# A change to a kernel

A Trainium2 kernel in raw Bass. Each change is traced through the code before it is run; then its result is given, and at the end why.

## The inputs

From the reference program:

~~~python
kernel_name = 'mk_decoder_preln_d1_seqx_r8_9a05ab'
~~~

The reference program's inputs, by name, type and shape:

~~~text
x: float32 [4, 256, 256]
ctx_512: float32 [4, 256, 64]
L0_attn_Wq: float32 [256, 1024]
L0_attn_Wk: float32 [256, 2048]
L0_attn_Wv: float32 [256, 2048]
L0_attn_Wb: float32 [256, 16]
L0_attn_Wa: float32 [256, 8]
L0_attn_A_log: float32 [8]
L0_attn_dt_bias: float32 [8]
L0_attn_conv_q_w: float32 [1024, 1, 4]
L0_attn_conv_k_w: float32 [2048, 1, 4]
L0_attn_conv_v_w: float32 [2048, 1, 4]
L0_attn_Wg: float32 [256, 1024]
L0_attn_norm_w: float32 [128]
L0_attn_Wo: float32 [1024, 256]
L0_xattn_Wq: float32 [64, 64]
L0_xattn_Wk: float32 [64, 64]
L0_xattn_gamma_raw: float32 []
L0_ffn_gate_w: float32 [8, 256]
L0_ffn_base_gate_up: float32 [256, 1408]
L0_ffn_base_down: float32 [704, 256]
L0_ffn_expert_gate_up: float32 [8, 256, 1408]
L0_ffn_expert_down: float32 [8, 704, 256]
~~~

## The kernel

This version passes the check below. Parts that the changes do not touch are left out, as marked.

~~~python
from contextlib import ExitStack
import numpy as np
import concourse.bass as bass
from concourse import mybir
F32 = mybir.dt.float32
ALU = mybir.AluOpType
ACT = mybir.ActivationFunctionType
P = 128
BATCH, SEQ, HID = 4, 256, 256
T = BATCH * SEQ
KT_H = HID // P
TT_N = T // P
HEADS, DH = 8, 128
STEPS = 64
CH = SEQ // STEPS
MU = 2 * STEPS
BC = BATCH * CH
# ... lines 18 to 20 left out
CONV = 4
EPS = 1e-5
CTX = 64
# ... lines 24 to 30 stand in the diff
def mask_table():
    j = np.arange(P)[:, None]
# ... lines 33 to 50 left out
    out["tiles"] = np.broadcast_to(np.arange(SLOT_TILES), (P, SLOT_TILES))
# ... lines 52 to 60 left out
def some(v):
    return not isinstance(v, int) or v > 0
class Head:
    def __init__(self, h, par, use):
        self.h, self.par, self.use = h, par, use
def run_heads(step):
    head = lambda h: Head(h, h % 2, h // 2) if 0 <= h < HEADS else None
    for s in range(HEADS + 3):
        step(head(s), head(s - 1), head(s - 2), head(s - 3))
def number(A, B, C, E):
    return A.h if A else B.h + 1 if B else C.h + 2 if C else E.h + 3
def four(kind):
# ... lines 73 to 96 stand in the diff
    return [] if step < 2 else [step - 2] if step < HEADS else [HEADS - 2, HEADS - 1] if step == HEADS else []
def order_table():
# ... lines 99 to 111 left out
def attention(nc, ctx, t, dram):
    sb, sem = t["sb"], t["sem"]
    masks, gam, gwT = t["masks"], t["gam"], t["gwT"]
    def mask(name, first=0, rows=P):
# ... lines 116 to 131 left out
    scal = sb("scal", [P, HEADS, 4, BC])
    cw = sb("cw", [P, HEADS, 5, CONV])
    normw = sb("normw", [P, 1])
    wbuf = [sb(f"wbuf{i}", [P, KT_H, 5, DH]) for i in range(2)]
    wo = [sb(f"wo{i}", [P, HID]) for i in range(2)]
    wg = [sb(f"wg{i}", [P, KT_H, DH]) for i in range(2)]
    cwh = [sb(f"cwh{i}", [P, 5, CONV]) for i in range(2)]
# ... lines 139 to 141 left out
    vtok = [sb(f"vtok{i}", [P, BATCH, CH, DH]) for i in range(2)]
    mq = [sb(f"mq{i}", [P, BATCH, CH, STEPS]) for i in range(2)]
    gate = [sb(f"gate{i}", [P, T]) for i in range(2)]
    R = sb("R", [P, BATCH, DH])
    U = R
    S = sb("S", [P, BATCH, DH])
# ... lines 148 to 151 left out
    kend = sb("kend", [P, BATCH, CH - 1, DH])
# ... lines 153 to 167 left out
    g_cols, g_rows = g_sums[:, 0, :, :], g_sums[:, 1, :, :].rearrange("p h n -> p (h n)")
# ... lines 169 to 179 left out
    bankA, bankB, bankN, bankC = t["banks"][0:2], t["banks"][2:5], t["banks"][5], t["banks"][6:8]
# ... lines 181 to 191 left out
    zero = oT[:, 0, :]
    zero_done, slots_zeroed = sem("zero_done"), sem("slots_zeroed")
# ... lines 194 to 196 left out
    mix_in = sem("mix_in")
# ... lines 198 to 215 left out
    ctx_in = sem("ctx_in")
# ... lines 217 to 226 left out
    scal_done = sem("scal_done")
# ... lines 228 to 234 left out
    proj_done = sem("proj_done")
    evac_done = sem("evac_done")
    conv_step = sem("conv_step")
    silu_done = sem("silu_done")
# ... lines 239 to 241 left out
    cols_done = sem("cols_done")
# ... lines 243 to 288 left out
    og_step = sem("og_step")
    acc_done = sem("acc_done")
# ... lines 291 to 296 stand in the diff
    def raise_once(eng, who):
        for n in raised[who]:
            eng.sem_inc(n, 1)
    left = {"pair": qk_used, "kend": kend_done, "vtok": vtok_done, "p32": p32_done, "t32": t32_done, "x32": x32_done,
            "p64": p64_done, "t64": tt_done, "out": acc_done, "gate": gate_done}
# ... lines 302 to 308 left out
    def head_weights(i, h):
        w, j = (("Wq", 0), ("Wk", 0), ("Wk", 1), ("Wv", 0), ("Wv", 1))[i]
        return dram[w].rearrange("(k p) (j h n) -> p k j h n", p=P, n=DH, h=HEADS)[:, :, j, h, :]
# ... lines 312 to 315 left out
    def sync_program(sp):
        x_rows = dram["x"].rearrange("b s d -> (b s) d").rearrange("(n p) d -> p n d", p=P)
        for i in range(4):
            sp.dma_start(acc[:, 2 * i:2 * i + 2, :], x_rows[:, 2 * i:2 * i + 2, :]).then_inc(x_in[i], 16)
        sp.dma_start(wab[:, :, 0:16], dram["Wb"].rearrange("(k p) n -> p k n", p=P)).then_inc(small_in, 16)
        sp.dma_start(wab[:, :, 16:24], dram["Wa"].rearrange("(k p) n -> p k n", p=P)).then_inc(small_in, 16)
        sp.dma_start(rows[:, 0, :], dram["A_log"].rearrange("(a n) -> a n", a=1).to_broadcast([P, HEADS])).then_inc(small_in, 16)
        sp.dma_start(rows[:, 1, :], dram["dt_bias"].rearrange("(a n) -> a n", a=1).to_broadcast([P, HEADS])).then_inc(small_in, 16)
        for i, (w, j) in enumerate((("cq", 0), ("ck", 0), ("ck", 1), ("cv", 0), ("cv", 1))):
            src = dram[w].rearrange("(j h p) a k -> j p h (a k)", p=P, h=HEADS)[j]
            sp.dma_start(cw[:, :, i, :], src).then_inc(small_in, 16)
        sp.dma_start(normw[:, :], dram["norm_w"].rearrange("(p a) -> p a", a=1)).then_inc(small_in, 16)
        sp.dma_start(ctok.rearrange("p (n d) -> p n d", d=CTX),
                     dram["ctx"].rearrange("b s d -> (b s) d").rearrange("(n p) d -> p n d", p=P)).then_inc(ctx_in, 16)
        sp.dma_start(wqk[:, 0:CTX], dram["Wcq"]).then_inc(ctx_in, 16)
# ... lines 331 to 341 stand in the diff
                sp.wait_ge(topk_step, 2 * ROUNDS * (n - 1))
            sp.dma_start(simw[n % 2][:, :], dram["sim"][n]).then_inc(sim_in[n % 2], 16)
        def tiles_out():
            for i in range(4):
                sp.wait_ge(ctx_used, 8 + i)
                sp.dma_start(dram["sim"][2 * i:2 * i + 2].rearrange("n p m -> p n m"),
# ... lines 348 to 357 stand in the diff
        def gather(B):
            for u in range(2):
# ... lines 360 to 379 left out
        def scatter(B):
# ... lines 381 to 385 left out
            for q in (0, 2, 1, 3):
                rows_ = slice(q * NB, (q + 1) * NB)
                sp.dma_start(TT[B.par][rows_, :, :, rows_].rearrange("p b c n -> p (b c) n"),
                             back[q]).then_inc(tt_odd if q % 2 else tt_in, 16)
        def step(A, B, C, E):
            s = number(A, B, C, E)
            if B:
                gather(B)
            if s == 1:
# ... lines 395 to 400 stand in the diff
                sp.wait_ge(at_done, 8 * HEADS)
                sp.wait_ge(qk_used, 8 * HEADS)
# ... lines 403 to 409 stand in the diff
                    sp.wait_ge(b_mm, ORDER["gate", A.h - 2, 1] + 1)
                sp.dma_start(wg[A.par][:, :, :], dram["Wg"].rearrange("(k p) (h n) -> h p k n", p=P, n=DH)[A.h]).then_inc(wg_in[A.par], 16)
            if C:
                if C.h >= 2:
                    sp.wait_ge(b_mm, ORDER["out", C.h - 2, 3] + 1)
                sp.dma_start(wo[C.par][:, :], dram["Wo"].rearrange("(h p) n -> h p n", p=P)[C.h]).then_inc(wo_in[C.par], 16)
            if s == 0:
# ... lines 417 to 419 left out
                sp.wait_ge(rows_out, 32)
                difference_rows(0)
# ... lines 422 to 432 stand in the diff
    PROJ = [1, 2, 0, 3, 4]
    def context_products(pe, first, end):
# ... lines 435 to 440 stand in the diff
                pe.wait_ge(ctx_used, i - 1)
# ... lines 442 to 458 left out
    def context_copies(act, first, end):
        dst = [hT[:, 0:512], hT[:, 512:T], wqkT, qcT[:, 0:512], qcT[:, 512:T], kcT[:, 0:512], kcT[:, 512:T]] \
            + [simout[:, i * 512:(i + 1) * 512] for i in range(4)]
        for i, d in list(enumerate(dst))[first:end]:
            act.wait_ge(ctx_mm, i + 1)
            rows_, cols = d.shape[0], d.shape[1]
            nc.scalar.activation(d, bankC[i % 2][0:rows_, 0:cols], ACT.Copy).then_inc(ctx_used, 1)
    def tensor_program(pe):
# ... lines 467 to 484 left out
        def scalar_products():
            pe.wait_ge(g_done, 1)
            gf = g_sb[:, :, :].rearrange("p h n -> p (h n)")
            for i in range(2):
                half_ = slice(i * STEPS, (i + 1) * STEPS)
                mm(bankC[i][0:HEADS * BC // 2, 256:256 + STEPS], gf[half_, :],
                          mask("upto", i * STEPS, STEPS), start=True, stop=True)
            pe.wait_ge(beta_done, 1)
            for k in range(4):
                for i in range(2):
                    half_ = slice(i * STEPS, (i + 1) * STEPS)
                    out = bankC[i][:, k * 64:(k + 1) * 64]
                    if k < 3:
                        last = mm(out, mask(("cum", "rest", "ones")[k], i * STEPS, STEPS), gf[half_, :], start=True, stop=True)
                    else:
                        for j, m in enumerate(("even", "odd")):
                            last = mm(out, mask(m, i * STEPS, STEPS), beta_sb[half_, j, :, :].rearrange("p h n -> p (h n)"),
                                      start=j == 0, stop=j == 1)
# ... lines 503 to 514 stand in the diff
            last.then_inc(proj_done, 1)
        def gates(B, i, bank):
            if i == 0:
                pe.wait_ge(wg_in[B.par], 16 * (B.use + 1))
            for kt in range(KT_H):
                last = mm(bank[:, :], wg[B.par][:, kt, :], xnT[:, kt, i * 512:(i + 1) * 512], start=kt == 0, stop=kt == 1)
            return last
        def norm(A, i):
            pe.wait_ge(sq_done, 6 * A.h + i + 1)
            if i == 0 and A.h >= 3:
                pe.wait_ge(osums_turned, A.h - 2)
            elif i == 0 and A.h:
                pe.wait_ge(sums_done, 6 * A.h)
            elif i == 0:
                pe.wait_ge(sp_step, 1)
            if i == 4:
                pe.wait_ge(sums_done, 6 * A.h + 4)
            at = i % 4 * P
            for q in range(4):
                last = mm(bankN[32 * q:32 * q + 32, at:at + P], ones[:, 0:32],
                          sq[i % 2].rearrange("p (c t) -> p c t", t=P)[:, :, 32 * q:32 * q + 32], start=True, stop=True)
            last.then_inc(norm_mm, 1)
        def item(kind, n, X):
            h, par, bank = X.h, X.par, bankB[bank_of(kind, X.h, n)]
            bank_free(pe, kind, h, n)
            if kind == "gate":
                gates(X, n, bank).then_inc(b_mm, 1)
                return
            if kind == "out":
                out_proj(X, n, bank).then_inc(b_mm, 1)
# ... lines 545 to 552 stand in the diff
                    out = bank[:, c * P:(c + 1) * P]
                    if kind == "pair":
                        last = mm(bank[:, c * (MU + STEPS):(c + 1) * (MU + STEPS)], kraw[:, 2 * n + c, :], kq[:, 2 * n + c, :], start=True, stop=True)
                    elif kind == "kend":
# ... lines 557 to 562 left out
            if kind == "p32":
                pe.wait_ge(at_done, 8 * h + 4 * n + 4)
                pe.wait_ge(x1_done, 2 * h + 2)
            elif kind == "t32":
# ... lines 567 to 644 left out
        def mix_turn(n):
            pe.wait_ge(am_done, 2 * (n // 2) + 2)
            if n < 2:
                pe.wait_ge(conv_step, 30 * HEADS)
# ... lines 649 to 651 left out
                last = nc.tensor.transpose(bankA[n % 2][:, k * P:(k + 1) * P], t["am"][:, n // 2 * 2 + k, (n % 2) * P:(n % 2 + 1) * P], ident)
            last.then_inc(am_turned, 1)
        def out_proj(E, n, bank):
            if n == 0:
                pe.wait_ge(wo_in[E.par], 16 * (E.use + 1))
# ... lines 657 to 661 left out
        def step(A, B, C, E):
# ... lines 663 to 672 left out
            for slot in range(12):
                if C:
                    scan(C, slot)
                if s == 0 and slot == SCALARS_AT:
# ... lines 677 to 682 left out
                if A and 6 <= slot < 10:
# ... lines 684 to 695 stand in the diff
    def scalar_program(act):
        a = nc.scalar.activation
# ... lines 698 to 704 stand in the diff
        a(lnv[:, :], mv[:, :, 1], ACT.Ln, bias=eps).then_inc(lnv_done, 1)
        act.wait_ge(lnv_done, 1)
        a(rstd[:, :], lnv[:, :], ACT.Exp, scale=-0.5).then_inc(rstd_done, 1)
        for n in range(4):
            act.wait_ge(xnt_mm, n + 1)
            a(xnT[:, :, 2 * n * P:(2 * n + 2) * P].rearrange("p k (m c) -> p m k c", m=2),
              (bankB + [bankN])[n][:, :].rearrange("p (m k c) -> p m k c", m=2, k=2), ACT.Copy).then_inc(xnt_done, 1)
        n1, n2 = BC // 2 * HEADS, BC // 2 * HEADS * 2
        def gate_values():
            act.wait_ge(z_mm, 1)
            act.wait_ge(small_in, 160)
            a(zs[:, :, :], bankN[:, 0:BC // 2 * 24].rearrange("p (n c) -> p n c", c=24), ACT.Copy).then_inc(sp_step, 1)
# ... lines 717 to 722 left out
        def scalar_values():
            act.wait_ge(scal_mm, 1)
            for i in range(2):
# ... lines 726 to 747 stand in the diff
                item_done(act, "pair", A.h - 1, 7)
                act.wait_ge(kt_copied, 4 * A.h)
            if p == 4 and some(A.h):
                act.wait_ge(qe_done, 2 * A.h)
            if p == 6 and A.h:
                item_done(act, "vtok", A.h - 1, 3)
            dst = {0: kraw, 1: kraw, 2: qraw, 3: vraw, 4: vraw}[p // 2]
            src, chunks, j = y[half][:, :, :].rearrange("p b t -> p (b t)"), slice(half * 8, half * 8 + 8), (0, 1, 0, 0, 1)[p // 2]
            if p // 2 == 2:
                out = qraw[:, chunks, :]
            elif p // 2 < 2:
                out = kraw[:, chunks, :].rearrange("p m (t j) -> p m t j", j=2)[:, :, :, j]
            else:
                out = dst[:, :].rearrange("p (t j) -> p t j", j=2)[:, half * 512:(half + 1) * 512, j]
            if p // 2 <= 2:
                src = src.rearrange("p (m t) -> p m t", t=STEPS)
            a(out, src, ACT.Silu).then_inc(silu_done, 1)
        def gates(B, i, bank):
# ... lines 766 to 773 stand in the diff
            act.wait_ge(at_done, 8 * B.h + 8)
            for q in range(BLOCKS // 2, BLOCKS):
                block_out(act, 1, q).then_inc(a_out, 16)
        def pair_decays(A):
            act.wait_ge(dr_step, 2 * A.h + 2)
            if A.h:
                act.wait_ge(qk_used, 8 * A.h)
            a(dm[:, :, :], dr[:, :, :], ACT.Exp).then_inc(dm_done, 1)
        def square(A, i):
            if i >= 2:
# ... lines 784 to 790 stand in the diff
            act.wait_ge(o_done, 4 * C.h + 4)
# ... lines 792 to 794 left out
        def sigmoids():
# ... lines 796 to 799 left out
            act.wait_ge(mix_in, 48)
            a(gam[:, 1:2], gam[:, 0:1], ACT.Sigmoid).then_inc(gam_done, 1)
            a(t["am"], t["simb"], ACT.Sigmoid, scale=1.0 / 16).then_inc(sig_done, 1)
            act.wait_ge(gam_done, 3)
            act.wait_ge(sig_done, 1)
            a(t["am"], t["am"], ACT.Copy, scale=gam[:, 2:3]).then_inc(sig_done, 1)
# ... lines 806 to 812 stand in the diff
                a(kT[B.par][:, b, :, :], kraw[:, b * CH:(b + 1) * CH, :], ACT.Copy).then_inc(kt_copied, 1)
        def item(kind, n, B):
            if kind not in ("vtok", "p32", "t32", "x32", "p64", "t64", "kend", "gate"):
# ... lines 816 to 818 left out
            if kind == "kend":
# ... lines 820 to 823 left out
                for b in range(BATCH):
                    at = b * CH + n
                    last = a(kend[:, b, n, :], bank[:, b * P:(b + 1) * P], ACT.Copy, scale=sh[B.par][:, 1, at:at + 1])
# ... lines 827 to 845 left out
            if kind == "p32":
                a(P32[32:64, ms, :], tiles32[32:64, :, :], ACT.Copy)
                a(P32[96:128, ms, :], tiles32[96:128, :, :], ACT.Copy).then_inc(p32_done, 1)
            elif kind == "t32":
                a(tt[0:32, ms, 32:64], tiles32[0:32, :, :], ACT.Copy)
                a(tt[64:96, ms, 96:128], tiles32[64:96, :, :], ACT.Copy).then_inc(t32_done, 1)
            elif kind == "x32":
                a(XP[0:64, ms, :], full[0:64, :, :], ACT.Copy).then_inc(x32_done, 1)
            elif kind == "p64":
                a(XP[64:128, ms, :], full[64:128, :, :], ACT.Copy).then_inc(p64_done, 1)
            else:
                a(tt[0:64, ms, 64:128], full[0:64, :, :], ACT.Copy).then_inc(tt_done, 1)
        def scan(C, slot):
            c, ph = slot // 3, slot % 3
            if ph == 2:
                act.wait_ge(o_mm, 4 * C.h + c + 2)
                if c == 0:
                    if C.h == 0:
                        act.wait_ge(slots_zeroed, 16 * SLOT_TILES)
                    act.wait_ge(og_step, C.h + 1)
                    act.wait_ge(osq_done, C.h + 1)
                a(oT[:, :, c * STEPS:(c + 1) * STEPS], bankC[1][:, 0:BATCH * STEPS].rearrange("p (b t) -> p b t", b=BATCH),
                  ACT.Copy).then_inc(o_done, 1)
        def step(A, B, C, E):
# ... lines 870 to 874 left out
                            item(kind, n, stages[stage])
# ... lines 876 to 881 stand in the diff
                gather(B)
            for slot in range(12):
                if A and s not in EXP_AT and slot == 0:
                    pair_decays(A)
# ... lines 886 to 888 left out
                    gate_values()
# ... lines 890 to 908 stand in the diff
            fill(LAST)
        run_heads(step)
    def vector_program(dve):
# ... lines 912 to 921 left out
        for n in range(TT_N):
            v.tensor_scalar(xn[:, n, :], acc[:, n, :], mv[:, n, 0:1], rstd[:, n:n + 1], ALU.subtract, ALU.mult).then_inc(xn_done, 1)
# ... lines 924 to 931 left out
        def gate_ends():
# ... lines 933 to 936 left out
            v.scalar_tensor_tensor(out=g_sb[:, :, :].rearrange("p h n -> p n h"), in0=za, scalar=-1.0,
                                   in1=eA[:, :].rearrange("p (a h) -> p a h", a=1).to_broadcast([P, BC // 2, HEADS]), op0=ALU.mult,
                                   op1=ALU.mult).then_inc(g_done, 1)
            v.tensor_scalar(zt[:, 2, 0:n2], zt[:, 2, 0:n2], 1.0, 0.5, ALU.add, ALU.mult).then_inc(sp_step, 1)
# ... lines 941 to 946 left out
        def conv(A, p, taps):
            cb = PROJ[p // 2]
# ... lines 949 to 957 stand in the diff
            w = simw[n % 2][:, :]
            for k in range(first, end):
                if k == 0:
                    dve.wait_ge(sim_in[n % 2], 16 * (n // 2 + 1))
                if some(2 * ROUNDS * n + k):
                    dve.wait_ge(topk_step, 2 * ROUNDS * n + k)
                if k == 2 * ROUNDS - 1:
                    at = (TOPK - 1) % 8
                    ins = v.tensor_copy(thr[:, n:n + 1], m8[:, at:at + 1])
                elif k % 2 == 0:
                    ins = v.max(out=m8[:, :], in_=w)
                else:
                    ins = v.match_replace(out=w, in_to_replace=m8[:, :], in_values=w, imm_value=-3.0e38)
                ins.then_inc(topk_step, 1)
        def norm_sum(A, i):
# ... lines 973 to 985 left out
            else:
                v.tensor_scalar(qn[:, A.h, :], got, 1e-24, DH * EPS, ALU.max, ALU.mult).then_inc(sums_done, 2)
        def fold_beta(A):
            if some(A.h):
# ... lines 990 to 996 stand in the diff
                                   op1=ALU.mult).then_inc(beta_step, 1)
            dve.wait_ge(beta_step, 3 * A.h + 2)
            v.tensor_tensor(beta_n[:, :], beta_n[:, :], scal[:, :, 3, :][:, A.h, :], ALU.mult).then_inc(beta_step, 1)
        def item(kind, n, B):
            if kind not in ("pair", "out"):
# ... lines 1002 to 1007 left out
            b, cs = n // 2, slice(n % 2 * 2, n % 2 * 2 + 2)
# ... lines 1009 to 1011 left out
            v.tensor_tensor(aT[:, b, cs, :].rearrange("p c (t j) -> p c t j", j=2), both[:, :, 0:MU].rearrange("p c (t j) -> p c t j", j=2),
                            dx[:, 2 * n:2 * n + 2, :].rearrange("p c (n a) -> p c n a", a=1).to_broadcast([P, 2, STEPS, 2]),
                            ALU.mult).then_inc(at_done, 1)
            if n == 0 and B.h >= 2:
                dve.wait_ge(o_mm, 4 * (B.h - 1) + 1)
            v.tensor_tensor(mq[B.par][:, b, cs, :], both[:, :, MU:MU + STEPS], dm[:, 2 * n:2 * n + 2, :], ALU.mult).then_inc(qk_used, 1)
# ... lines 1018 to 1025 left out
        def scan(C, slot):
            c, ph = slot // 3, slot % 3
            h, par = C.h, C.par
            if ph == 0 and c > 0:
                if some(3 * h + c):
                    dve.wait_ge(ks_mm, 3 * h + c)
                for b in range(BATCH):
                    v.scalar_tensor_tensor(out=R[:, b, :], in0=bankC[0][:, b * P:(b + 1) * P],
                                           scalar=sh[par][:, 0, b * CH + c:b * CH + c + 1], in1=vtok[par][:, b, c, :],
                                           op0=ALU.mult, op1=ALU.add).then_inc(r_done, 1)
            if ph == 1:
# ... lines 1037 to 1040 left out
                v.tensor_tensor(U[:, :, :], bankC[1][:, :].rearrange("p (b n) -> p b n", b=BATCH),
                                sh[par][:, 3, :].rearrange("p (b c a) -> p b c a", b=BATCH, a=1)[:, :, c, :].to_broadcast([P, BATCH, DH]),
                                ALU.mult).then_inc(u_done, 1)
            if ph == 2 and c < CH - 1:
                dve.wait_ge(s_mm, 3 * h + c + 1)
                for b in range(BATCH):
                    if c == 0:
                        v.tensor_copy(S[:, b, :], bankC[0][:, b * P:(b + 1) * P]).then_inc(s_done, 1)
                    else:
                        v.scalar_tensor_tensor(out=S[:, b, :], in0=S[:, b, :], scalar=sh[par][:, 2, b * CH + c:b * CH + c + 1],
                                               in1=bankC[0][:, b * P:(b + 1) * P], op0=ALU.mult, op1=ALU.add).then_inc(s_done, 1)
        def gamma_parts():
            dve.wait_ge(gam_done, 1)
            v.tensor_scalar(gam[:, 2:3], gam[:, 1:2], 0.5, None, ALU.mult).then_inc(gam_done, 1)
            v.tensor_scalar(gam[:, 3:4], gam[:, 1:2], -1.0, 1.0, ALU.mult, ALU.add).then_inc(gam_done, 1)
        def mix_mask(n):
            if n == 0:
                dve.wait_ge(sig_done, 2)
            dve.wait_ge(topk_step, 2 * ROUNDS * (n + 1))
            v.scalar_tensor_tensor(out=t["am"][:, n, :], in0=t["simb"][:, n, :], scalar=thr[:, n:n + 1], in1=t["am"][:, n, :],
                                   op0=ALU.is_ge, op1=ALU.mult).then_inc(am_done, 1)
        def mix_add(n):
            dve.wait_ge(am_turned, n + 1)
            dve.wait_ge(am_done, n + 1)
            v.tensor_tensor(t["simb"][:, n, :], t["am"][:, n, :], bankA[n % 2][:, 0:SEQ], ALU.add).then_inc(mix_done, 1)
        def out_gate(C):
            dve.wait_ge(osq_done, C.h + 2)
            v.scalar_tensor_tensor(out=og[:, :], in0=oT[:, :, :].rearrange("p b t -> p (b t)"), scalar=normw[:, 0:1],
                                   in1=gate[C.par][:, :], op0=ALU.mult, op1=ALU.mult).then_inc(og_step, 1)
        def out_rms(E):
# ... lines 1071 to 1074 left out
            v.scalar_tensor_tensor(out=factor[:, :], in0=turned[:, 0:2 * P].rearrange("p (n r) -> p n r", r=32)[:, :, 0], scalar=1.0 / DH, in1=qn[:, E.h, :],
                                   op0=ALU.mult, op1=ALU.add).then_inc(osums_done, 1)
# ... lines 1077 to 1084 left out
        def step(A, B, C, E):
# ... lines 1086 to 1094 left out
            s, tiles = number(A, B, C, E), tiles_of(number(A, B, C, E))
            for slot in range(12):
                if s == 0 and slot == 0:
# ... lines 1098 to 1119 stand in the diff
                    mix_add(slot - 3)
                if B and slot == 9:
# ... lines 1122 to 1124 left out
                    fold_beta(A)
                if A and slot == 11:
# ... lines 1127 to 1132 stand in the diff
        run_heads(step)
    def gpsimd_program(pool):
        g = nc.gpsimd
# ... lines 1136 to 1147 stand in the diff
            if some(4 * A.h):
                pool.wait_ge(vtok_done, 4 * A.h)
            g.tensor_tensor(kn[:, :], ksum[:, :], half.to_broadcast([P, BC]), ALU.pow).then_inc(kn_done, 1)
# ... lines 1151 to 1153 left out
        def differences(h):
            pool.wait_ge(dr_in, 32 * (h + 1))
            if h == 0:
                pool.wait_ge(cols_done, 2)
            g.tensor_tensor(dr[:, :, :], dr[:, :, :], g_cols[:, h, :].rearrange("p (n a) -> p n a", a=1).to_broadcast([P, BC, STEPS]),
# ... lines 1159 to 1162 left out
        def fold_beta(A):
# ... lines 1164 to 1168 left out
            g.tensor_tensor(dx[:, :, :], dm[:, :, :], minus_beta[:, :].rearrange("p (n a) -> p n a", a=1).to_broadcast([P, BC, STEPS]),
                            ALU.mult).then_inc(fold_done, 1)
        def scalars(A):
            h = A.h
            if not isinstance(h, int) or h >= 2:
# ... lines 1174 to 1176 left out
            g.tensor_copy(sh[A.par][:, 0:3, :].rearrange("p a k -> p (a k)"),
                          scal[:, :, 0:3, :].rearrange("p h a k -> p h (a k)")[:, h, :])
# ... lines 1179 to 1185 stand in the diff
                        if some(4 * (A.h - 1)):
                            pool.wait_ge(o_mm, 4 * (A.h - 1) + 1)
                g.tensor_tensor(qE[A.par][:, 2 * i:2 * i + 2, :, :].rearrange("p b c t -> p (b c) t"), qraw[:, i * 8:(i + 1) * 8, :],
                                ex[:, i * 8:(i + 1) * 8, :], ALU.mult).then_inc(qe_done, 1)
# ... lines 1190 to 1207 left out
        def invert(B):
            n = 3 + 2 * (NB - 1) - 1
            pool.wait_ge(blk_in, 32 * (B.h + 1))
            for j in range(NB - 1):
# ... lines 1212 to 1214 left out
                g.tensor_tensor(step_term, inv[:, 0:r, j:j + 1].to_broadcast([P, r, k]), blk[:, j:j + 1, j + 1:].to_broadcast([P, r, k]),
                                ALU.mult).then_inc(inv_step, 1)
                pool.wait_ge(inv_step, n * B.h + 2 * j + 4)
                g.tensor_tensor(inv[:, 0:r, j + 1:], inv[:, 0:r, j + 1:], step_term, ALU.add).then_inc(inv_done if j == NB - 2 else inv_step, 1)
        def step(A, B, C, E):
# ... lines 1220 to 1228 stand in the diff
            if E:
                out_rms(E)
# ... lines 1231 to 1244 stand in the diff
    return {"sync": sync_program, "pe": tensor_program, "act": scalar_program, "dve": vector_program, "pool": gpsimd_program}
FF = 704
# ... lines 1247 to 1252 left out
def feed_forward(nc, t, dram):
    sb, sem, acc, thr = t["sb"], t["sem"], t["acc"], t["thr"]
# ... lines 1255 to 1257 left out
    masks, gam, gwT = t["masks"], t["gam"], t["gwT"]
# ... lines 1259 to 1264 left out
    tile_no, filled = (masks[:, MASK_AT[n][0]:MASK_AT[n][0] + MASK_AT[n][1]] for n in ("tiles", "filled"))
# ... lines 1266 to 1280 left out
    slot = sb("f_slot", [P, 2, TT_N], mybir.dt.uint32)
    expf = sb("f_expf", [P, SLOT_TILES])
    expi = sb("f_expi", [P, SLOT_TILES], mybir.dt.int32)
    xg = [sb(f"f_xg{i}", [P, HID]) for i in range(2)]
    xgT = [sb(f"f_xgT{i}", [P, KT_H, P]) for i in range(2)]
    yb = [sb(f"f_yb{i}", [P, HID]) for i in range(2)]
    back = [sb(f"f_back{i}", [P, HID]) for i in range(4)]
    x2T = sb("f_x2T", [P, KT_H, T])
# ... lines 1289 to 1291 left out
    wgu = sb("f_wgu", [P, WAYS, KT_H, 2 * FF])
    wdn = sb("f_wdn", [P, WAYS, FT, HID])
    last_w = wgu[:, WAYS - 1, :, :].rearrange("p k n -> p (k n)")
# ... lines 1295 to 1301 stand in the diff
    f_x2 = sem("f_x2")
    f_ln2 = sem("f_ln2")
# ... lines 1304 to 1337 left out
    def sync_program(sp):
        free(sp)
        def fetch(m, par, use):
            if not isinstance(m, int) or m >= 2:
                sp.wait_ge(f_at_mm, 2 * (m + BASE_FIRST) - 6)
            sp.dma_start(xg[par][:, :], dram["slots_x"][m]).then_inc(xg_in[par], 16)
# ... lines 1344 to 1364 left out
        def store(m, par):
            sp.wait_ge(f_y, m + 1)
            sp.dma_start(dram["slots_y"][m], yb[par][:, :]).then_inc(y_out[par], 16)
        for par in range(2):
# ... lines 1369 to 1377 left out
        for n in range(TT_N):
# ... lines 1379 to 1381 left out
            sp.dma_start(dram["out"].rearrange("b s d -> (b s) d")[n * P:(n + 1) * P], acc[:, n, :]).then_inc(f_out, 16)
        sp.wait_ge(f_out, 16 * TT_N)
    def tensor_program(pe):
# ... lines 1385 to 1421 left out
        def turn_job(job, par, e, products, turn=None):
# ... lines 1423 to 1452 left out
        first = base(0, 0)
# ... lines 1454 to 1477 left out
    def scalar_program(act):
# ... lines 1479 to 1505 left out
        def silu(job, half):
            act.wait_ge(f_gu_mm, 4 * job + 2 * half + 1)
            if some(job):
                act.wait_ge(f_act, 2 * job - 1 + half)
            a(sg[:, half, :], gu[2 * half][:, 0:FFH], ACT.Silu).then_inc(f_silu, 1)
        def copy_t(job, par, turn=None):
# ... lines 1512 to 1522 left out
        def turn_job(job, par, turn=None):
# ... lines 1524 to 1536 left out
    def vector_program(dve):
# ... lines 1538 to 1545 left out
        def moments(i, g):
            tiles = range(g * TT_N // 2, (g + 1) * TT_N // 2)
# ... lines 1548 to 1609 left out
        def place():
# ... lines 1611 to 1617 left out
            counts, tiles, ends, begin = (start[:, i, :] for i in range(4))
# ... lines 1619 to 1710 left out
def build(nc, dram):
    with ExitStack() as ctx:
        t = {}
        t["sem"] = lambda name: ctx.enter_context(nc.semaphore(name))
        t["banks"] = [ctx.enter_context(nc.psum_tensor(f"bank{i}", [P, 512], F32)) for i in range(8)]
# ... lines 1716 to 1753 left out
def kernel(**inputs):
# ... lines 1755 to 1759 left out
    arrays, dram = {}, {}
    for short, name in NAMES.items():
# ... lines 1762 to 1765 left out
        dram[short] = nc.dram_tensor(f"in_{short}", a.shape, _mybir.dt.from_np(a.dtype), kind="ExternalInput").ap()
    table = _np.concatenate([MASKS[k] for k in MASKS], axis=1)
    arrays["in_masks"] = table
    dram["masks"] = nc.dram_tensor("in_masks", table.shape, F32, kind="ExternalInput").ap()
    dram["sim"] = nc.dram_tensor("similarities", (TT_N, P, SEQ), F32, kind="Internal").ap()
    dram["slots_x"] = nc.dram_tensor("slots_x", (SLOT_TILES, P, HID), F32, kind="Internal").ap()
    dram["slots_y"] = nc.dram_tensor("slots_y", (JOBS, P, HID), F32, kind="Internal").ap()
    dram["out"] = nc.dram_tensor("out_0", (BATCH, SEQ, HID), F32, kind="ExternalOutput").ap()
# ... lines 1774 to 1776 left out
~~~

## The check

Each version is built for the chip and then run in the instruction-level simulator with its race detector on. The run must end, and the outputs must be finite and agree with the reference within bounds. A version can fail by a data race, a semaphore race, a deadlock, NaN or inf, wrong values, a read of memory that it has not written, or a refusal by the build. The simulator fills memory that was never written with NaN and refuses most reads of bytes that still belong to an earlier tile. The race detector takes semaphore waits and drains, with what follows from them, as order. Queue order serves between TensorE's matmuls and transposes, except in the row-tile case below; on another engine it does not order a compute instruction's write after an earlier compute instruction's read, whatever the distance. It also counts as data races, when nothing orders them, two engines on one PSUM bank and 32-partition quadrant, reads included; two matmuls from different row tiles of one tiling mode into one bank and quadrant; and two Pool instructions in which different Q7 cores both read or both write the same 16 partitions, the cores being counted from each operand's start partition. A wait on an engine's compute instruction covers its earlier compute instructions. Most reads of SBUF or PSUM bytes last written under another tensor's name are refused, padding included.

## Change 1, to the kernel above

~~~diff
--- before.py
+++ after.py
@@ -24,7 +24,6 @@
 TOPK = int(SEQ * 0.3)
 ROUNDS = -(-TOPK // 8)
 LN_EXP = "natural_log_exp_and_others"
-K_PROJ = 10
 EXPERTS = 8
 JOBS = 2 * T // P + EXPERTS - 1
 SLOT_TILES = JOBS + JOBS % 2
@@ -73,24 +72,33 @@
     return [(kind, b) for b in range(BATCH)]
 FIRST, BLOCKS_64, LAST = "first", "blocks of 64", "last"
 FILL = {FIRST: {"B": [("pair", n) for n in range(BC // 2)]},
-        1: {"E": [("out", 0)], "B": [("vtok", 0)]},
-        2: {"B": [("vtok", 1)]},
-        3: {"B": [("vtok", 2)]},
-        4: {"E": [("out", 1)], "B": [("gate", 0)]},
-        5: {"B": [("vtok", 3)]},
+        1: {"E": [("out", 0)]},
+        3: {"B": [("gate", 0)]},
+        4: {"E": [("out", 1)]},
+        5: {"B": [("gate", 1)]},
         6: {"B": [("kend", 0)]},
         7: {"E": [("out", 2)]},
         8: {"B": [("kend", 1)]},
-        9: {"B": [("kend", 2), ("gate", 1)]},
-        10: {"B": [("p32", 0), ("p32", 1)], "E": [("out", 3)]},
-        11: {"B": [("t32", 0), ("t32", 1)]},
+        9: {"B": [("kend", 2), ("vtok", 0), ("vtok", 1)]},
+        10: {"B": [("p32", 0), ("p32", 1), ("vtok", 2)], "E": [("out", 3)]},
+        11: {"B": [("t32", 0), ("t32", 1), ("vtok", 3)]},
         BLOCKS_64: {"B": [("x32", 0), ("x32", 1)]},
         LAST: {"B": [("p64", 0), ("p64", 1), ("t64", 0), ("t64", 1)]}}
 PLACES = [FIRST] + list(range(12)) + [BLOCKS_64, LAST]
 LAG = {"A": 0, "B": 1, "C": 2, "E": 3}
 B_BANKS = 3
-SCALARS_AT = 3
-EXP_AT = {0: 7, 1: 2}
+SCALARS_AT = 2
+EXP_AT = {0: 11, 1: 8}
+def projection(slot, A, B):
+    X, p = (A, slot) if slot < 4 else (B, slot + 2) if slot < 8 else (A, slot - 4)
+    return (X, p) if X else None
+def projection_table():
+    out = []
+    run_heads(lambda A, B, C, E: out.extend(projection(slot, A, B) for slot in range(10)))
+    return {(x[0].h, x[1]): i for i, x in enumerate(x for x in out if x)}
+PROJECTION = projection_table()
+def nth(h, p):
+    return PROJECTION[h, p] + 1
 def items_at(place):
     return FILL.get(place, {}).items()
 def tiles_of(step):
@@ -291,6 +299,7 @@
     t["acc_done"] = acc_done
     sim_in = [sim_in0, sim_in1]
     w_in = [w_in0, w_in1]
+    wv_in = [sem(f"wv_in{i}") for i in range(2)]
     wo_in = [wo_in0, wo_in1]
     wg_in = [sem(f"wg_in{i}") for i in range(2)]
     raised = {"pe": [o_mm, oss_mm, u_mm], "dve": [acc_done, og_step], "act": [osq_done]}
@@ -331,11 +340,16 @@
         sp.dma_start(wqk[:, CTX:2 * CTX], dram["Wck"]).then_inc(ctx_in, 16)
         sp.dma_start(gam[:, 0:1], dram["gamma"].rearrange("(a n) -> a n", a=1).to_broadcast([P, 1])).then_inc(mix_in, 16)
         def weights(h):
-            for i in range(5):
+            for i in range(3):
                 sp.dma_start(wbuf[h % 2][:, :, i, :], head_weights(i, h)).then_inc(w_in[h % 2], 16)
+        def value_weights(h):
+            if h >= 2:
+                sp.wait_ge(proj_done, nth(h - 2, 9))
+            for i in range(3, 5):
+                sp.dma_start(wbuf[h % 2][:, :, i, :], head_weights(i, h)).then_inc(wv_in[h % 2], 16)
         def loads(h):
             if h >= 2:
-                sp.wait_ge(proj_done, K_PROJ * (h - 1))
+                sp.wait_ge(proj_done, nth(h - 2, 5))
             weights(h)
         def tile_in(n):
             if n >= 2:
@@ -348,10 +362,10 @@
                              simout[:, i * 512:(i + 1) * 512].rearrange("p (n m) -> p n m", n=2)).then_inc(sim_out, 16)
             sp.wait_ge(sim_out, 64)
         sp.wait_ge(zero_done, 1)
-        for m in range(SLOT_TILES):
-            sp.dma_start(dram["slots_x"][m], zero).then_inc(slots_zeroed, 16)
-        for k in range(KT_H):
-            sp.dma_start(gwT[:, k, :], dram["gate_w"].rearrange("e (k p) -> k p e", p=P)[k], allow_slow_non_contiguous=True).then_inc(mix_in, 16)
+        def zero_slots(first, end):
+            for m in range(first, end):
+                sp.dma_start(dram["slots_x"][m], zero).then_inc(slots_zeroed, 16)
+        zero_slots(0, 4)
         blocks = a_blocks.rearrange("(p x) -> p x", x=NB * NB)
         solved = inverses.rearrange("(p r k i) -> k p r i", k=2, r=HALF, i=NB)
         back = inverses.rearrange("(n q r i) -> q r n i", n=BC, q=BLOCKS, r=NB)
@@ -395,6 +409,8 @@
                 decay_rows(1)
             if A and A.h < HEADS - 1:
                 loads(A.h + 1)
+            if A and A.h:
+                value_weights(A.h)
             if 2 <= s <= HEADS:
                 tile_in(s - 1)
             if s == HEADS:
@@ -403,7 +419,7 @@
                 sp.wait_ge(qe_done, 2 * HEADS)
                 sp.wait_ge(kt_copied, 4 * HEADS)
                 sp.wait_ge(sq_done, 6 * HEADS)
-                sp.wait_ge(silu_done, 10 * HEADS)
+                sp.wait_ge(silu_done, nth(HEADS - 1, 5))
                 sp.dma_start(t["simb"], dram["sim"].rearrange("n p m -> p n m")).then_inc(simb_in, 16)
             if A:
                 if A.h >= 2:
@@ -422,11 +438,15 @@
                 decay_rows(0)
             if A and A.h < HEADS - 1:
                 difference_rows(A.h + 1)
+            if s == 1:
+                zero_slots(4, SLOT_TILES)
             if B:
                 scatter(B)
             if A and 1 <= A.h < HEADS - 1:
                 decay_rows(A.h + 1)
             if s == 1:
+                for k in range(KT_H):
+                    sp.dma_start(gwT[:, k, :], dram["gate_w"].rearrange("e (k p) -> k p e", p=P)[k], allow_slow_non_contiguous=True).then_inc(mix_in, 16)
                 tiles_out()
                 tile_in(0)
         run_heads(step)
@@ -435,6 +455,7 @@
         mm = nc.tensor.matmul
         if first == 0:
             pe.wait_ge(ctx_in, 48)
+            pe.wait_ge(scal_done, 2)
         for i in range(first, end):
             bank = bankC[i % 2]
             if some(i - 1):
@@ -503,12 +524,15 @@
             last.then_inc(scal_mm, 1)
         def proj(A, p):
             wblk = PROJ[p // 2]
+            i = PROJECTION[A.h, p]
             if p == 0:
-                pe.wait_ge(w_in[A.par], 5 * 16 * (A.use + 1))
+                pe.wait_ge(w_in[A.par], 3 * 16 * (A.use + 1))
+            if p == 6:
+                pe.wait_ge(wv_in[A.par], 2 * 16 * (A.use + 1))
             if A.h == 0 and p < 2:
                 pe.wait_ge(xnt_done, 2 * p + 2)
-            if 30 * A.h + 3 * p > 3:
-                pe.wait_ge(conv_step, 30 * A.h + 3 * p - 3)
+            if i > 1:
+                pe.wait_ge(conv_step, 3 * (i - 1))
             for kt in range(KT_H):
                 last = mm(bankA[p % 2][:, :], wbuf[A.par][:, kt, wblk, :], xnT[:, kt, (p % 2) * 512:(p % 2 + 1) * 512],
                           start=kt == 0, stop=kt == 1)
@@ -545,8 +569,10 @@
                 return
             if kind in ("pair", "vtok", "kend"):
                 b = n
-                if b == 0 and kind != "kend":
-                    pe.wait_ge(silu_done, 10 * h + {"pair": 6, "vtok": 10}[kind])
+                if b == 0 and kind == "pair":
+                    pe.wait_ge(silu_done, nth(h, 5))
+                if b % 2 == 0 and kind == "vtok":
+                    pe.wait_ge(silu_done, nth(h, 8 + b // 2))
                 if kind == "kend":
                     pe.wait_ge(kt_copied, 4 * h + 4)
                 for c in range(2 if kind == "pair" else CH):
@@ -684,12 +710,11 @@
                     norm(A, slot - 6)
                 if s == 0 and slot == 0:
                     gate_logits()
-                if A and slot < 10:
-                    proj(A, slot)
-                if A and slot == 11:
-                    norm(A, 4)
+                if slot < 10 and projection(slot, A, B):
+                    proj(*projection(slot, A, B))
             fill(BLOCKS_64)
             if A:
+                norm(A, 4)
                 norm(A, 5)
             fill(LAST)
         run_heads(step)
@@ -698,7 +723,7 @@
         raise_once(act, "act")
         act.dma_start(masks[:, :], dram["masks"]).then_inc(masks_in, 16)
         for i in (1, 2, 0, 3, 4):
-            act.dma_start(wbuf[0][:, :, i, :], head_weights(i, 0)).then_inc(w_in[0], 16)
+            act.dma_start(wbuf[0][:, :, i, :], head_weights(i, 0)).then_inc((w_in if i < 3 else wv_in)[0], 16)
         nc.scalar.preload_act_table_set(LN_EXP)
         act.wait_ge(masks_in, 16)
         act.wait_ge(mv_done, TT_N)
@@ -726,22 +751,27 @@
                 a(g_rows[0:HEADS * BC // 2, i * STEPS:(i + 1) * STEPS], bankC[i][0:HEADS * BC // 2, 256:256 + STEPS],
                   ACT.Copy).then_inc(rows_done, 1)
             for i in range(2):
-                v = bankC[i][:, 0:256].rearrange("p (i h n) -> p i h n", i=4, h=HEADS)
-                ns = slice(i * BC // 2, (i + 1) * BC // 2)
+                v, ns = scalar_bank(i)
+                a(scal[:, :, 3, ns], v[:, 3, :, :], ACT.Copy)
+                a(g_cols[:, :, ns], v[:, 0, :, :], ACT.Copy).then_inc(cols_done, 1)
+        def scalar_bank(i):
+            return bankC[i][:, 0:256].rearrange("p (i h n) -> p i h n", i=4, h=HEADS), slice(i * BC // 2, (i + 1) * BC // 2)
+        def scalar_decays():
+            for i in range(2):
+                v, ns = scalar_bank(i)
                 a(scal[:, :, 0:3, ns].rearrange("p h i n -> p i h n"), v[:, 0:3, :, :], ACT.Exp).then_inc(scal_done, 1)
-                a(scal[:, :, 3, ns], v[:, 3, :, :], ACT.Copy).then_inc(scal_done, 1)
-                a(g_cols[:, :, ns], v[:, 0, :, :], ACT.Copy).then_inc(cols_done, 1)
         def evac(A, p):
-            act.wait_ge(proj_done, K_PROJ * A.h + p + 1)
-            if some(10 * A.h + p - 1):
-                act.wait_ge(silu_done, 10 * A.h + p - 1)
+            i = PROJECTION[A.h, p]
+            act.wait_ge(proj_done, i + 1)
+            if i > 1:
+                act.wait_ge(silu_done, i - 1)
             if p == 0:
                 act.wait_ge(cwh_done, A.h + 1)
             cb = PROJ[p // 2]
             a(y[p % 2][:, :, :].rearrange("p b t -> p (b t)"), bankA[p % 2][:, :], ACT.Copy,
               scale=cwh[A.par][:, cb, 3:4]).then_inc(evac_done, 1)
         def silu(A, p):
-            act.wait_ge(conv_step, 30 * A.h + 3 * p + 3)
+            act.wait_ge(conv_step, 3 * nth(A.h, p))
             half = p % 2
             if p == 0 and some(A.h):
                 act.wait_ge(sq_done, 6 * A.h)
@@ -766,8 +796,9 @@
             if B.h >= 2:
                 act.wait_ge(og_step, B.h)
             a(gate[B.par][:, i * 512:(i + 1) * 512], bank[:, :], ACT.Silu).then_inc(gate_done, 1)
+        def exp_table():
+            nc.scalar.preload_act_table_set(LN_EXP)
         def decays(A):
-            nc.scalar.preload_act_table_set(LN_EXP)
             act.wait_ge(ex_in, 32 * (A.h + 1))
             a(ex[:, :, :], ex[:, :, :], ACT.Exp).then_inc(ex_done, 1)
         def gather(B):
@@ -784,7 +815,7 @@
                 act.wait_ge(norm_mm, 6 * A.h + i - 1)
             if i == 0 and (not isinstance(A.h, int) or A.h >= 2):
                 act.wait_ge(oss_mm, A.h - 1)
-            act.wait_ge(silu_done, 10 * A.h + (4 if i < 4 else 6))
+            act.wait_ge(silu_done, nth(A.h, 3 if i < 4 else i))
             src = kraw[:, 4 * i:4 * i + 4, :] if i < 4 else qraw[:, (i - 4) * 8:(i - 3) * 8, :]
             a(sq[i % 2].rearrange("p (m c) -> p m c", m=4 if i < 4 else 8), src, ACT.Square).then_inc(sq_done, 1)
         def out_square(C, head):
@@ -806,7 +837,7 @@
         def keep_k(B):
             for b in range(BATCH):
                 if b == 0:
-                    act.wait_ge(silu_done, 10 * B.h + 4)
+                    act.wait_ge(silu_done, nth(B.h, 3))
                 if b == 0 and (not isinstance(B.h, int) or B.h >= 2):
                     act.wait_ge(ks_mm, 3 * (B.h - 1))
                     item_done(act, "kend", B.h - 2, 2)
@@ -876,6 +907,7 @@
             s = number(A, B, C, E)
             fill(FIRST)
             if A and s not in EXP_AT:
+                exp_table()
                 decays(A)
             if B:
                 keep_k(B)
@@ -890,19 +922,25 @@
                 fill(slot)
                 if s == 0 and slot == SCALARS_AT:
                     scalar_values()
-                if slot == EXP_AT.get(s, -1):
-                    decays(A)
-                    pair_decays(A)
                 if s == 1 and slot < 11:
                     context_copies(act, slot, slot + 1)
-                if s == HEADS and slot == 7:
+                if 2 <= slot and projection(slot - 2, A, B):
+                    silu(*projection(slot - 2, A, B))
+                if s == HEADS and slot == 9:
                     sigmoids()
-                if A and 2 <= slot:
-                    silu(A, slot - 2)
-                if A and 5 <= slot <= 10:
+                if A and 5 <= slot <= 8:
                     square(A, slot - 5)
-                if A and slot < 10:
-                    evac(A, slot)
+                if A and slot == 11:
+                    square(A, 4)
+                    square(A, 5)
+                if slot < 10 and projection(slot, A, B):
+                    evac(*projection(slot, A, B))
+                if slot == EXP_AT.get(s, -1):
+                    exp_table()
+                    pair_decays(A)
+                    decays(A)
+                    if s == 0:
+                        scalar_decays()
             fill(BLOCKS_64)
             if C:
                 out_square(C, A.h if A else HEADS - 1)
@@ -949,9 +987,9 @@
             src = bankA[p % 2][:, :].rearrange("p (b t) -> p b t", b=2)
             for k in taps:
                 if k == 1:
-                    dve.wait_ge(evac_done, 10 * A.h + p + 1)
+                    dve.wait_ge(evac_done, nth(A.h, p))
                 else:
-                    dve.wait_ge(conv_step, 30 * A.h + 3 * p + k - 1)
+                    dve.wait_ge(conv_step, 3 * PROJECTION[A.h, p] + k - 1)
                 v.scalar_tensor_tensor(out=y[p % 2][:, :, k:], in0=src[:, :, 0:SEQ - k], scalar=cwh[A.par][:, cb, 3 - k:4 - k],
                                        in1=y[p % 2][:, :, k:], op0=ALU.mult, op1=ALU.add).then_inc(conv_step, 1)
         def topk(n, first, end):
@@ -990,7 +1028,7 @@
                 dve.wait_ge(fold_done, A.h)
                 dve.wait_ge(sh_done, A.h)
             dve.wait_ge(sums_done, 6 * A.h + 4)
-            dve.wait_ge(scal_done, 5)
+            dve.wait_ge(cols_done, 2)
             v.reciprocal(beta_n[:, :], ksum[:, :]).then_inc(beta_step, 1)
             dve.wait_ge(beta_step, 3 * A.h + 1)
             v.scalar_tensor_tensor(out=minus_beta[:, :], in0=beta_n[:, :], scalar=-1.0, in1=scal[:, :, 3, :][:, A.h, :], op0=ALU.mult,
@@ -1098,22 +1136,24 @@
                     gate_sums()
                 if s == 0 and slot == 1:
                     gate_ends()
-                if A and 1 <= slot <= 10:
-                    conv(A, slot - 1, (1,))
+                todo = projection(slot - 1, A, B) if 1 <= slot <= 10 else None
+                if todo:
+                    conv(*todo, (1,))
                 if C:
                     scan(C, slot)
-                if A and 1 <= slot <= 10:
-                    conv(A, slot - 1, (2, 3))
+                if todo:
+                    conv(*todo, (2, 3))
                 fill(slot)
                 if tiles and slot == 0:
                     topk(tiles[0], 0, 5 if A else 8)
                 if A and tiles and slot == 2:
                     topk(tiles[0], 5, 9)
-                if not A and tiles and slot == 5:
-                    topk(tiles[0], 8, 2 * ROUNDS)
+                if not A and tiles and 1 <= slot <= 3:
+                    topk(tiles[0], 4 * slot + 4, 4 * slot + 8)
+                if not A and tiles and 4 <= slot <= 8:
+                    topk(tiles[1], 2 * slot - 8, 2 * slot - 6)
                 if not A and tiles and slot == 9:
                     gamma_parts()
-                    topk(tiles[1], 0, 2 * ROUNDS)
                 if s == HEADS + 1 and slot < TT_N:
                     mix_mask(slot)
                 if s == HEADS + 1 and 3 <= slot < 3 + TT_N:
@@ -1127,6 +1167,8 @@
                     if tiles:
                         topk(tiles[0], 9, 2 * ROUNDS)
                     norm_sum(A, 1)
+            if not A and tiles:
+                topk(tiles[1], 10, 2 * ROUNDS)
             fill(LAST)
             if C:
                 out_gate(C)
@@ -1136,12 +1178,10 @@
         g.memset(zero, 0.0).then_inc(zero_done, 1)
         pool.wait_ge(masks_in, 16)
         pool.wait_ge(small_in, 160)
-        def start(A):
-            h = A.h
-            if not isinstance(h, int) or h >= 2:
-                if some(30 * (h - 1)):
-                    pool.wait_ge(conv_step, 30 * (h - 1))
-            g.tensor_copy(cwh[A.par][:, :, :].rearrange("p a k -> p (a k)"),
+        def taps(h):
+            if h >= 2:
+                pool.wait_ge(conv_step, 3 * nth(h - 2, 9))
+            g.tensor_copy(cwh[h % 2][:, :, :].rearrange("p a k -> p (a k)"),
                           cw[:, :, :, :].rearrange("p h a k -> p h (a k)")[:, h, :]).then_inc(cwh_done, 1)
         def norm(A):
             pool.wait_ge(sums_done, 6 * A.h + 4)
@@ -1179,7 +1219,7 @@
             g.tensor_copy(sh[A.par][:, 3, :], beta_n[:, :]).then_inc(sh_done, 1)
         def q_decay(A):
             for i in range(2):
-                pool.wait_ge(silu_done, 10 * A.h + 5 + i)
+                pool.wait_ge(silu_done, nth(A.h, 4 + i))
                 if i == 0:
                     pool.wait_ge(ex_done, A.h + 1)
                     if not isinstance(A.h, int) or A.h >= 2:
@@ -1220,9 +1260,9 @@
             if B and B.h:
                 clear(B)
                 unit(B)
-            if A:
-                start(A)
             if A and A.h == 0:
+                taps(0)
+                taps(1)
                 clear(A)
                 unit(A)
                 differences(0)
@@ -1231,14 +1271,16 @@
             if B:
                 invert(B)
             if A:
-                if A.h == 0:
-                    pool.wait_ge(scal_done, 4)
-                    g.tensor_scalar(scal[:, :, 0, :], scal[:, :, 0, :], -1.0, None, ALU.mult).then_inc(scal_done, 1)
-                    pool.wait_ge(scal_done, 5)
                 fold_beta(A)
                 norm(A)
+                if A.h == 0:
+                    pool.wait_ge(scal_done, 2)
+                    g.tensor_scalar(scal[:, :, 0, :], scal[:, :, 0, :], -1.0, None, ALU.mult).then_inc(scal_done, 1)
+                    pool.wait_ge(scal_done, 3)
                 scalars(A)
                 q_decay(A)
+                if 1 <= A.h < HEADS - 1:
+                    taps(A.h + 1)
                 if A.h < HEADS - 1:
                     differences(A.h + 1)
         run_heads(step)
@@ -1295,7 +1337,7 @@
     prev_w = wgu[:, WAYS - 2, :, :].rearrange("p k n -> p (k n)")
     third_w = wgu[:, WAYS - 3, :, :].rearrange("p k n -> p (k n)")
     simb = last_w[:, 0:2048].rearrange("p (n m) -> p n m", n=TT_N)
-    t["simb"], t["am"] = simb, prev_w[:, 0:2048].rearrange("p (n m) -> p n m", n=TT_N)
+    t["simb"], t["am"] = simb, prev_w[:, 416:416 + 2048].rearrange("p (n m) -> p n m", n=TT_N)
     xn2 = third_w[:, 0:2048].rearrange("p (n m) -> p n m", n=TT_N)
     f_mv = sem("f_mv")
     f_rstd = sem("f_rstd")
~~~

### Trace

1. Hunks in order.
- `K_PROJ` is removed.
- `FILL`: `vtok` moves to places 9, 9, 10, 11 and `gate` to 3 and 5. `SCALARS_AT` is 2, `EXP_AT` is {0: 11, 1: 8}. `projection`, `PROJECTION` and `nth` are new.
- `wv_in` is new. The weight loads split into `w_in` (blocks 0 to 2) and `wv_in` (3, 4).
- SP: `zero_slots` splits, the `gwT` load moves to s == 1, the `simb` wait becomes `nth(7, 5)`.
- PE: `scal_done >= 2` before context; `proj`, `item` waits renumbered; `norm(A, 4)` follows `BLOCKS_64`.
- ACT: `scalar_values` loses the Exp and two increments to `scalar_decays`; `evac`, `silu`, `square`, `keep_k` renumbered; `sigmoids` at slot 9.
- DVE: `conv` renumbered; `fold_beta` waits on `cols_done`; `topk` is spread out.
- Pool: `taps` replaces `start`; the negation of `scal[:, :, 0, :]` moves.
- `am` starts at column 416 of `prev_w`.

2. Numbering. Slots 0 to 3 give A p 0..3, slots 4 to 7 give B p 6..9, slots 8 and 9 give A p 4, 5. Step 0 has indices 0..5. Step s in 1..7 has base 10s-4: A p0..3, B p6..9, A p4, 5. Step 8 has B=7 p6..9 at 76..79. So `nth(0,5)=6`, `nth(0,9)=14`, `nth(1,5)=16`, `nth(7,5)=76`, `nth(7,9)=80`. Every step holds an even count, so the parity of i equals that of p, and `bankA[p % 2]` and `y[p % 2]` still alternate.

3. The chain. `proj` i waits `conv_step >= 3*(i-1)`, which covers convs 0..i-2, the last readers of its bank. `evac` waits `silu_done >= i-1`, the last reader of `y`. `conv` waits `evac_done >= i+1`. `silu` waits `3*(i+1)`. In step 0, p4 sits at slot 8 and needs conv p2 from slot 3. In step 8, i=76 needs `conv_step >= 225`, and step 7 ends at 228. All are reachable.

4. Weights. `PROJ` maps p0..5 to blocks 1, 2, 0 and p6..9 to blocks 3, 4, matching the split. `w_in` gains 48 per head and `wv_in` 32. `value_weights(2)` in step 2 waits `nth(0,9)=14`, reached in step 1. `loads(2)` in step 1 waits 6, reached in step 0. Head 0's value blocks come from ACT on `wv_in[0]`. The next DMA on that semaphore waits for head 0's p9, which follows PE's wait for 32, so the count is unambiguous.

5. Taps. `taps(0)`, `taps(1)` run in step 0. `taps(2)` at the end of step 1 waits `3*14=42`, all convs of head 0. `evac` of head 0 reads `cwh[0]` before those convs. `evac` p0 waits `cwh_done >= h+1`, and taps are issued in order of h, up to `taps(7)` in step 6.

6. `vraw` and `vtok`. `silu` p6 of head h now runs in step h+1 at slot 6 and waits on `vtok` (h-1, 3), place 11 of step h. p6, p7 write j=0; p8 writes j=1 of half 0 at ACT slot 8, p9 half 1 at slot 9. `vtok` 0 waits `nth(h,8)`, `vtok` 2 waits `nth(h,9)`, at PE places 9 and 10. ACT's `fill(slot)` precedes `silu` in the slot: `fill(9)` needs `silu` p8 (slot 8), `fill(10)` needs p9 (slot 9). No cycle forms. The overwrite of `vtok[par]` is guarded in lines 827 to 845, which are left out. Pool `norm(A)` waits `vtok_done >= 4*A.h`, now complete at place 11 of the same step; ACT's copies show no printed wait on Pool's later work.

7. Squares. `square` 0..3 at slots 5..8 wait `nth(h,3)`, written at slot 5 just before. `norm` 0..3 run at PE slots 6..9. At slot 11, `silu` p5 precedes `square(4)`, `square(5)`, waiting `nth(h,4)`, `nth(h,5)` and `norm_mm >= 6h+3`, `6h+4`, both from PE slots 8, 9. PE's `norm(4)` follows `fill(BLOCKS_64)`, whose `x32` inputs come from ACT `fill(11)`, ahead of the squares.

8. `scal_done`. ACT now gives 2 and Pool 1, total 3. PE waits 2 before context in step 1. Can Pool's increment meet that wait? Pool increments only after its own wait for 2, so 2 is always ACT's pair. The `bankC` reads of `scalar_values` are earlier on ACT and covered. ACT's slot 11 of step 0 waits on `dr_step` and `ex_in`, produced by `differences(0)` and `decay_rows(0)` after `cols_done` and `rows_out` from slot 2. In steps 0 and 1 `C` is empty, so no scan touches `bankC` before the Exp.

9. `fold_beta` on DVE reads `scal[:, :, 3, :]` after `cols_done >= 2`; each increment rides the Copy after the one that writes `scal`, and covers it. Pool `scalars` reads 0:3 after the wait for 3. Pool `fold_beta(0)` needs `dm` from ACT slot 11, ahead of `scalar_decays`, so that order is consistent.

10. `ex` in step 1. `decays(1)` at slot 8 waits `ex_in >= 64`; `decay_rows(1)` is issued early in SP's step 1 and depends on step-0 work. `value_weights(1)` follows with no wait; PE needs it only in step 2.

11. Zero slots. `scan` waits `16 * SLOT_TILES` in step 2 before writing `oT`, and both batches are issued by step 1, ahead of `scatter`. `mix_in` still totals 48: gamma plus two `gwT` loads, waited for in step 8.

12. `topk`. TOPK=76, ROUNDS=10, 20 operations per tile. In step 8, tile 6 runs 0..8, 8..12, 12..16, 16..20. Tile 7 runs 0..2 through 8..10 in slots 4..8, then 10..20. Both are complete and in order. `gamma_parts` at DVE slot 9 needs `gam_done >= 1` from `sigmoids` at ACT slot 9. ACT then waits for 3, while DVE's `fill(9)` before it holds only B items outside `pair` and `out`; DVE's slot-8 conv needs `evac` p9 from ACT slot 7. The pair resolves.

13. `simb` and `am`. The `simb` load waits `silu_done >= 76`, which no longer covers head 7's `vraw` writes in step 8. `sigmoids` writes `am` at slot 9 after `silu` p9, before `vtok` 1..3 have necessarily read `vraw`. Does `am` or `simb` alias `vraw`? `prev_w` has 2*2*704 = 2816 columns; 416+2048 = 2464 is in range, ending 352 columns before `last_w`. The waits listed (`at_done`, `qk_used`, `qe_done`, `kt_copied`, `sq_done`) concern q and k buffers. The allocation lines are left out, so the overlap cannot be settled. `mix_turn` still waits `conv_step >= 240`, the full total.

14. Every printed count closes and no cycle was found. The riskiest new accesses are the late `bankC` read in `scalar_decays`, closed by `pe.wait_ge(scal_done, 2)`, and the `am` write at its new offset, whose neighbours are unseen. A data race there is the main alternative. The forecast is a pass.

Verdict before the run: it passes the check (chance of passing: 62 in 100).

### Result

The version passed the check. It also gave the right result on a Trainium2 chip.

## Why change 1 passed

A near version failed with a data race:

~~~text
PsumBankConflict: PSUM bank conflict (core 0): PE WRITE(bank6) and the earlier Activation READ(bank6) both use PSUM bank 6, partitions 0-31, and nothing orders them: the earlier instruction is Activation instruction #44 and engine PE is only synchronized with Activation instructions through #42.
Prior Instruction I-4746 : ACT Activation out=[dt.float32@scal_set:[[512, 128], [16, 3], [64, 8], [1, 8]]] in=[dt.float32@bank6_set:[[512, 128], [1, 192]], 0, 1, 0] func=ActivationFunctionType.Exp  update:S[scal_done]++1
[cut]
~~~

From that version to this one:

~~~diff
--- before.py
+++ after.py
@@ -456,4 +456,5 @@
         if first == 0:
             pe.wait_ge(ctx_in, 48)
+            pe.wait_ge(scal_done, 2)
         for i in range(first, end):
             bank = bankC[i % 2]
~~~

The riskiest place is `bankC`, which is `t["banks"][6:8]`. The Exp that reads it moved from `scalar_values` to `scalar_decays`, at the end of slot 11 of step 0 (`EXP_AT = {0: 11, 1: 8}`), after that step's last `evac`. Before the change it ran at slot 3, ahead of `evac` instructions that PE waits on through `conv_step`.

`context_products` then writes `bankC[i % 2]`. For i = 0 the printed waits were only `ctx_in`, which DMAs raise. The added `pe.wait_ge(scal_done, 2)` orders the write. Each of the two Exp instructions adds 1, and Pool's increment follows `pool.wait_ge(scal_done, 2)`, so 2 always means both banks have been read.

The near version lacks that line. Its message names I-4746, an Exp from `bank6_set` into `scal_set` that updates `scal_done`. This is `scalar_decays` with i = 0, Activation #44, while PE was synchronized only through #42. The PE writer is not named; it is likely the first context product.

The rule is in the message and in the Trainium skill, "PSUM — Partial Sum Buffer": two engines on one bank and quadrant at once collide, and a colliding reader mostly gets wrong data. The near version on a chip: not run.

The trace in hindsight. Step 8 decided it: it counted `scal_done` as 2 from ACT and 1 from Pool, and showed that only ACT's pair can meet PE's wait. Step 14 named the same line, which is the one the near version lacks.

Step 13 is false in one count. `vtok` 0 and 1 both stand at place 9, and ACT's `fill(9)` copies them out before `sigmoids` in that slot, so only `vtok` 2 and 3 can still be reading `vraw` when `am` is written. The slip does not touch the result.

Several steps rested on left-out lines: step 6 (the guard on `vtok[par]`), step 7 (what `x32` waits for), steps 8 and 10 (the body of `decay_rows`) and step 13 (the allocation around `am` and `simb`). The pass with the race detector on settles the doubts of steps 6 and 13: no unordered overlap was reported.

To carry over. When a read of a PSUM bank moves later in an engine's program, find the next TensorE write to that bank and check that one of its waits still covers the moved read. Then check that no other engine's increment can meet that wait value first.
